# A change to a kernel

A Trainium2 kernel in raw Bass. Each change is traced through the code before it is run; then its result is given, and at the end why.

## The inputs

From the reference program:

~~~python
kernel_name = 'mk_macaron_d1_jaxref_r2_d80416'
_drawn_inputs = setup_inputs
def setup_inputs(seed: int=0):
    np.random.seed(seed)
    _w = jnp.asarray
    def _L0_attn_setup():
        import jax, jax.numpy as jnp
        import numpy as np
        BSZ, T, D, N, R = (2, 1024, 1024, 16, 128)
        key = jax.random.key(seed)
        ks = jax.random.split(key, 5)
        x = jax.random.normal(ks[0], (BSZ, T, D), dtype=jnp.float32)
        W_xproj = jax.random.normal(ks[1], (R + 2 * N, D), dtype=jnp.float32) * 0.02
        W_dt = jax.random.normal(ks[2], (D, R), dtype=jnp.float32) * 0.02
        b_dt = jnp.exp(jax.random.uniform(ks[3], (D,), minval=np.log(0.001), maxval=np.log(0.1)).astype(jnp.float32))
        A_log = jax.random.normal(ks[4], (D, N), dtype=jnp.float32) * 0.01
        D_param = jnp.ones((D,), dtype=jnp.float32)
        return {'x': x, 'W_xproj': W_xproj, 'W_dt': W_dt, 'b_dt': b_dt, 'A_log': A_log, 'D_param': D_param}
    _L0_attn_in = _L0_attn_setup()
    def _L0_ffn_setup():
        import jax, jax.numpy as jnp
        import numpy as np
        TOPK = 4
        key = jax.random.key(seed)
        k_x, k_a, k_b, k_w, k_bias = jax.random.split(key, 5)
        b, s, h, j, a, r = (4, 1024, 1024, 1024, 64, 16)
        x = jax.random.normal(k_x, (b, s, h), dtype=jnp.float32)
        A = jax.random.normal(k_a, (a, r, h), dtype=jnp.float32) * 0.02
        B = jax.random.normal(k_b, (a, j, r), dtype=jnp.float32) * 0.02
        W = jax.random.normal(k_w, (j, h), dtype=jnp.float32) * 0.02
        bias = jax.random.normal(k_bias, (j,), dtype=jnp.float32) * 0.02
        return {'x': x, 'A': A, 'B': B, 'W': W, 'bias': bias}
    _L0_ffn_in = _L0_ffn_setup()
    _d = {'L0_attn_x': _L0_attn_in['x'], 'L0_attn_W_xproj': _L0_attn_in['W_xproj'], 'L0_attn_W_dt': _L0_attn_in['W_dt'], 'L0_attn_b_dt': _L0_attn_in['b_dt'], 'L0_attn_A_log': _L0_attn_in['A_log'], 'L0_attn_D_param': _L0_attn_in['D_param'], 'L0_ffn_A': _L0_ffn_in['A'], 'L0_ffn_B': _L0_ffn_in['B'], 'L0_ffn_W': _L0_ffn_in['W'], 'L0_ffn_bias': _L0_ffn_in['bias']}
    _x0 = _d['L0_attn_x']
    _d['L0_attn_x'] = jax.random.normal(jax.random.fold_in(jax.random.key(seed), 1), (2, 2048, 1024), dtype=_x0.dtype)
    del _x0
    return _d
def setup_inputs(seed=0):
    import zlib
    import numpy as np
    out = dict(_drawn_inputs(seed))
    spreads = {'L0_attn_D_param': (1.0, 0.2)}
    factors = {'L0_attn_b_dt': 5.578, 'L0_attn_A_log': 8.0, 'L0_ffn_A': 3.11, 'L0_ffn_bias': 3.66}
    for name, (base, spread) in spreads.items():
        noise = np.random.default_rng([zlib.crc32(name.encode()), seed]).standard_normal(out[name].shape)
        drawn = base * np.exp(spread * noise) if base else spread * noise
        out[name] = jnp.asarray(drawn.astype(out[name].dtype))
    for name, factor in factors.items():
        out[name] = (out[name] * factor).astype(out[name].dtype)
    return out
~~~

## The kernel

This version passes the check below. Parts that the changes do not touch are left out, as marked.

~~~python
import concourse.bass as bass
from concourse import mybir
from contextlib import ExitStack
P = 128
NG = 32
TOPK = 4
EPS = 1e-5
X_SCALE = 1024.0
V_SCALE = 2.0 ** -21
NH = 4
NPR = 3
NXT = 3
# ... lines 13 to 18 left out
        self.u, self.kind, self.p, self.h = u, kind, u % 2, u // 2
# ... lines 20 to 23 left out
        self.after = None
        self.f1s, self.f2s, self.z_end = 0, 0, 0
def plan(NF, NCH, KD):
    NSL = NCH * NG + 3
    slot_unit, first = {}, 0
    for u in range(SCAN0, SCAN1):
        last = (u + 1 - SCAN0) * (NCH * NG) // (SCAN1 - SCAN0)
# ... lines 31 to 44 left out
    f1_at = [a.u for a in us if a.kind == 1]
    for n in range(NSL):
        us[slot_unit[n][0]].slots.append(n)
    NTL = NCH * KD
    prev = (0, 0)
    for t in range(NTL):
# ... lines 51 to 54 left out
        if t % KD == 0:
            f = f1_at[4 * (t // KD) + 3]
# ... lines 57 to 60 left out
    for a, b in zip(us, us[1:] + [None]):
        a.after = b
        f1s += a.kind == 1
        f2s += a.kind == 2
# ... lines 65 to 67 left out
def build(nc, x, AT, BT, WT, bias, WxT, WdtT, b_dt, A_log, D_par, out):
    f32, f16, bf16, i32 = mybir.dt.float32, mybir.dt.float16, mybir.dt.bfloat16, mybir.dt.int32
    ALU, ACT, AX = mybir.AluOpType, mybir.ActivationFunctionType, mybir.AxisListType
    RMAX = bass.bass_isa.ReduceOp.max
    BSZ, T, D = x.shape
    KD = D // P
    R16 = 16
    NE = AT.shape[1] // R16
    NS = 16
    NN = 4
    NJ = P // NN
# ... lines 79 to 81 left out
    NF = NTOK // P
    CT = 4 * P
    NCH = NTOK // CT
    CB = NCH // BSZ
    HF = D // 2
    KB = KD // 2
    NGRP = NCH * NG
    x_r = x.rearrange("b t d -> (b t) d")
    out_r = out.rearrange("b t d -> (b t) d")
    x2_d = nc.dram_tensor("x2_scratch", (NTOK, D), f32, kind="Internal").ap()
    xnT_d = nc.dram_tensor("xnT_scratch", (NTOK, D), f32, kind="Internal").ap()
# ... lines 93 to 98 stand in the diff
    dr_u = dr_d.rearrange("(u p) t -> p u t", p=P)
    US = plan(NF, NCH, KD)
    ctx = ExitStack()
    with ctx:
        def sb(name, shape, dt=f32):
            return ctx.enter_context(nc.sbuf_tensor(name, shape, dt))
        def sem(name):
            return ctx.enter_context(nc.semaphore(name))
        wA = sb("wA", [P, 2, KD, D], f16)
        wB = sb("wB", [P, 2, KD, D], f16)
        wW = sb("wW", [P, 2, KD, D], f16)
        wx = sb("wx", [P, KD, NX])
        wdt = sb("wdt", [RX, D])
        mreg = sb("mreg", [P, (4 * NH + 4 * NPR + 8 + NXT + 3) * CT])
        o = 0
        Hr = mreg[:, o:o + 4 * NH * CT].rearrange("p (g s t) -> p g s t", g=NH, s=4); o += 4 * NH * CT
        Dr = mreg[:, o:o + 2 * NPR * CT].rearrange("p (s t) -> p s t", s=2 * NPR); o += 2 * NPR * CT
        Ur = mreg[:, o:o + 2 * NPR * CT].rearrange("p (s t) -> p s t", s=2 * NPR); o += 2 * NPR * CT
        Br = mreg[:, o:o + 4 * CT].rearrange("p (s t) -> p s t", s=4); o += 4 * CT
        Cr = mreg[:, o:o + 4 * CT].rearrange("p (s t) -> p s t", s=4); o += 4 * CT
# ... lines 119 to 125 stand in the diff
        auxs3 = auxs[:, :].rearrange("p (k t) -> p k t", k=KD)
        xT = sb("xT", [P, 2, KD, P], f16)
        sel = sb("sel", [P, D])
        sel3 = sel[:, :].rearrange("p (a r) -> p a r", r=R16)
        un = sel[:, :].bitcast(f16).rearrange("p (c a r) -> p c a r", c=2, r=R16)
# ... lines 131 to 136 stand in the diff
        onesb = sb("onesb", [P, P], bf16)
        idf = sb("idf", [P, P])
        idh = sb("idh", [P, P], f16)
        Em = sb("Em", [P, NJ])
        nA = sb("nA", [P, P])
        hst = sb("hst", [P, P])
        bdt = sb("bdt", [P, KD])
        Dp = sb("Dp", [P, KD])
        n2 = sb("n2", [P, NE + 4])
        n2m = sb("n2m", [P, NE + 4])
# ... lines 147 to 153 stand in the diff
        lnb = {n: {k: sb(f"{n}_{k}", [P, w]) for k, w in
                   (("st", 12), ("mv", 2), ("ve", 1), ("r0", 1), ("t", 1), ("r", 1), ("nm", 1))} for n in ("ln1", "ln2")}
        def pb(name, shape, dt=f32):
            return ctx.enter_context(nc.psum_tensor(name, shape, dt))
        pv = pb("pv", [P, 2, HF])
        po = pb("po", [P, 2, HF])
        pt = pb("pt", [P, HF])
        pA = pb("pA", [P, 2, CT])
        py = pb("py", [P, CT])
        pth = (pt[:, :].bitcast(f16), pv[:, 0, :].bitcast(f16))
        ptn = (pv[:, 0, :], pt[:, :])
        pj = pv[:, 0, :]
# ... lines 166 to 174 stand in the diff
        s_stx = [sem(f"s_stx{n}") for n in range(2)]
        s_stn = sem("s_stn"); s_stp = sem("s_stp"); s_std = sem("s_std")
        s_mv = sem("s_mv"); s_xn = sem("s_xn")
        s_xT = sem("s_xT"); s_xhi = sem("s_xhi"); s_xlo = sem("s_xlo")
        s_vec = sem("s_vec"); s_sq = sem("s_sq"); s_n2 = sem("s_n2"); s_mk = sem("s_mk"); s_gm = sem("s_gm")
        s_u = sem("s_u"); s_uT = sem("s_uT"); s_uc = sem("s_uc")
        s_out = sem("s_out"); s_res = sem("s_res")
        s_mv2 = sem("s_mv2"); s_xn2 = sem("s_xn2")
        s_nT = sem("s_nT"); s_nc = sem("s_nc"); s_pj = sem("s_pj"); s_pc = sem("s_pc")
        s_yT = sem("s_yT"); s_ya = sem("s_ya")
        s_ldr = sem("s_ldr")
        s_ldb = [sem(f"s_ldb{n}") for n in range(4)]; s_ldc = [sem(f"s_ldc{n}") for n in range(4)]
        s_ldt = [sem(f"s_ldt{n}") for n in range(NXT)]; s_sty = [sem(f"s_sty{n}") for n in range(NXT)]
        s_ldd = [sem(f"s_ldd{n}") for n in range(NPR)]; s_ldu = [sem(f"s_ldu{n}") for n in range(NPR)]
        s_z = sem("s_z"); s_l = sem("s_l"); s_du = sem("s_du"); s_dc = sem("s_dc")
        s_dA = sem("s_dA"); s_sc = sem("s_sc"); s_sv = sem("s_sv"); s_bm = sem("s_bm"); s_cm = sem("s_cm")
        s_e = sem("s_e"); s_y = sem("s_y")
        block = ctx.enter_context(nc.Block())
        def column(i):
            return 16 * (i // 16 % KD) + i % 16
        def slot_of(a, n):
            return a.slots[n] if n < len(a.slots) else None
        def blocks_in(a):
            groups = [g for g in a.slots if g < NGRP]
# ... lines 199 to 219 stand in the diff
                if b.kind == 2:
                    row = b.v * P
                    sp.wait_ge(s_out, a.u * 2 + 2)
                    for n in range(NXT):
                        sp.wait_ge(s_sty[n], 16 * len(range(n, (b.v // 4 + 1) * KD, NXT)))
                    src = yT_d[row:row + P, :].rearrange("p (k t) -> p k t", t=P)
                    sp.dma_start(auxy, src).then_inc(s_ldy, 16)
            def load_x(b, a):
                sp.wait_ge(s_stx[b.p], b.h * 16)
                sp.wait_ge(s_xn2, a.f1s - (a.kind == 1))
                row = (b.w if b.kind == 1 else b.v) * P
                sp.dma_start(xin[:, b.p, :], (x_r if b.kind == 1 else x2_d)[row:row + P, :]).then_inc(s_ldx[b.p], 16)
            def pair_of(t, what, h):
                rows = dd_d[(2 * t + what) * P:(2 * t + what + 1) * P, :].rearrange("(j s) t -> j (s t)", s=4)
                return rows[:, 2 * h * CT:2 * (h + 1) * CT].unsqueeze(1).broadcast_to([NJ, NN, 2 * CT])
# ... lines 235 to 246 left out
            def spread_b(q, g):
                sp.wait_ge(s_stp, 32 * (4 * q + 4))
                sp.wait_ge(s_bm, 2 * max(NG * q - 4 + g + 1, 0) if q else 0)
                src = bc_d[NN * g:NN * (g + 1), q * CT:(q + 1) * CT].unsqueeze(0).broadcast_to([NJ, NN, CT])
                sp.dma_start(Br[:, g, :], src).then_inc(s_ldb[g], 16)
            def spread_c(q, g):
                sp.wait_ge(s_stp, 32 * (4 * q + 4))
                sp.wait_ge(s_cm, NG * q - 4 + g + 1 if q else 0)
                src = bc_d[NS + NN * g:NS + NN * (g + 1), q * CT:(q + 1) * CT].unsqueeze(0).broadcast_to([NJ, NN, CT])
                sp.dma_start(Cr[:, g, :], src).then_inc(s_ldc[g], 16)
            def load_ranks(q):
                sp.wait_ge(s_stp, 32 * (4 * q + 4))
                sp.wait_ge(s_z, KD * q)
                sp.dma_start(pieces(drT), dr_u[:, 4 * q:4 * q + 4, :]).then_inc(s_ldr, 16)
            def load_tile(t):
                q, k = t // KD, t % KD
# ... lines 263 to 267 left out
            def store_tile(t):
                q, k = t // KD, t % KD
                sp.wait_ge(s_y, t + 1)
                sp.dma_start(yT_u[:, 4 * q:4 * q + 4, k, :], pieces(xt[:, t % NXT, :])).then_inc(s_sty[t % NXT], 16)
            def slot(a, n):
                G = slot_of(a, n)
# ... lines 274 to 289 left out
            def unit(l, a, b):
                late = l if l and l.kind == 1 else None
# ... lines 292 to 296 left out
                if late:
                    sp.wait_ge(s_nc, late.w * 2 + 2)
                    sp.dma_start(xnT_d[late.w * P:(late.w + 1) * P, :], auxs[:, :]).then_inc(s_stn, 16)
# ... lines 300 to 317 left out
                dst = (x2_d if a.kind == 1 else out_r)[(a.w if a.kind == 1 else a.v) * P:, :][0:P, :]
                sp.dma_start(dst, xin[:, a.p, :]).then_inc(s_stx[a.p], 16)
# ... lines 320 to 323 left out
            for l, a in zip([None] + US, US):
# ... lines 325 to 328 left out
        def _(pool):
            pool.memset(idf[:, :], 0.0).then_inc(s_idz, 1)
            pool.memset(idh[:, :], 0.0).then_inc(s_idz, 1)
            pool.wait_ge(s_idz, 2)
            for m in (idf, idh):
# ... lines 334 to 342 stand in the diff
                pool.wait_ge(s_ldb[g], 16 * (G // NG + 1))
                b = Br[:, g, :].unsqueeze(1)
                pair = [(2 * t + h) % NPR for h in range(2)]
                if g in (1, 2) and pair[0] < pair[1]:
                    u = Ur[:, 2 * pair[0]:2 * pair[0] + 4, :]
                    pool.tensor_tensor(Hr[:, G % NH, :, :], u, b.broadcast_to([P, 4, CT]), ALU.mult).then_inc(s_bm, 2)
                    return
                for h in range(2):
                    pool.wait_ge(s_ldu[pair[h]], 16 * ((2 * t + h) // NPR + 1))
                    u = Ur[:, 2 * pair[h]:2 * pair[h] + 2, :]
                    pool.tensor_tensor(Hr[:, G % NH, 2 * h:2 * h + 2, :], u, b.broadcast_to([P, 2, CT]),
                                       ALU.mult).then_inc(s_bm, 1)
            def times_c(G):
                g = G % 4
                pool.wait_ge(s_sv, G + 1)
# ... lines 358 to 363 stand in the diff
                if G + 2 < NGRP:
                    times_b(G + 2)
                times_c(G)
        @block.tensor
        def _(pe):
            pe.wait_ge(s_id, 3)
            def blocks(dst, src, sem_done, idt):
                for k in range(KB):
                    last = nc.tensor.transpose(dst[:, k * P:(k + 1) * P], src(k), idt)
                last.then_inc(sem_done, 1)
            def product(dst, lhs, w, nb, third, first, stop):
                if third < 2:
                    for k in range(third * KB, (third + 1) * KB):
                        for wb in range(2):
                            last = nc.tensor.matmul(dst, lhs[:, 0, k, :], w[:, wb, k, nb * HF:(nb + 1) * HF],
                                                    start=(first and k == 0 and wb == 0), stop=False)
                else:
                    for k in range(KD):
                        last = nc.tensor.matmul(dst, lhs[:, 1, k, :], w[:, 0, k, nb * HF:(nb + 1) * HF],
                                                start=False, stop=(stop and k == KD - 1))
                return last
            def norm_blocks(b, half):
                if half == 0:
                    pe.wait_ge(s_xn, b.u + 1)
                pe.wait_ge(s_uc, max(b.u * 2 - half, 0))
                blocks(ptn[half], lambda k: xn[:, (half * KB + k) * P:(half * KB + k + 1) * P], s_xT, idf[:, :])
            def y_blocks(b, half):
                if half == 0:
                    pe.wait_ge(s_ldy, b.v * 16 + 16)
# ... lines 393 to 398 stand in the diff
                    pe.wait_ge(s_xlo, b.u * 2 + (1 if third == 0 else 2))
                last = product(pv[:, nb, :], xT, wA, nb, third, True, True)
# ... lines 401 to 406 stand in the diff
                product(po[:, nb, :], xT, wW, nb, third, False, False)
            def routed_blocks(a, part):
                pe.wait_ge(s_u, a.u * 2 + 1 + part)
                for k in range(KD):
# ... lines 411 to 416 stand in the diff
                if third == 2:
                    last.then_inc(s_out, 1)
            def scan_blocks(l, half):
                if half == 0:
                    pe.wait_ge(s_xn2, l.w + 1)
                else:
# ... lines 423 to 428 stand in the diff
                    for k in range(KD):
                        last = nc.tensor.matmul(pj[:, n * P:(n + 1) * P], wx[:, k, col:col + P], auxs3[:, k, :],
                                                start=(k == 0), stop=(k == KD - 1))
                last.then_inc(s_pj, 1)
            def z(a, pos):
# ... lines 434 to 436 left out
                q, k = t // KD, t % KD
# ... lines 438 to 442 left out
            def states(a, n):
                G = slot_of(a, n)
# ... lines 445 to 451 left out
                for s in range(4):
                    last = nc.tensor.matmul(py[32 * s:32 * s + 32, :], Em[:, :], Hr[:, G % NH, s, :],
                                            start=(g == 0), stop=(g == 3), tile_position=(0, 32 * s))
                last.then_inc(s_e, 1)
            def unit(l, a, b):
                late = l if l and l.kind == 1 else None
                y = b if b and b.kind == 2 else None
# ... lines 459 to 501 left out
                if b:
                    experts(b, 0, 0)
                if b:
                    experts(b, 0, 1)
                if b:
                    experts(b, 0, 2)
                if b:
                    pe.wait_ge(s_dc, a.z_end)
                    experts(b, 1, 0)
                if b:
                    experts(b, 1, 1)
# ... lines 513 to 540 stand in the diff
                nc.scalar.activation(t["ve"][:, :], t["mv"][:, 1:2], ACT.Identity, bias=cst[:, 0:1])
                nc.scalar.activation(t["nm"][:, :], t["mv"][:, 0:1], ACT.Identity, scale=-1.0)
                act.drain()
                nc.scalar.activation(t["r0"][:, :], t["r0"][:, :], ACT.Exp, scale=-0.5)
                act.drain()
                nc.scalar.activation(t["t"][:, :], t["ve"][:, :], ACT.Identity, scale=t["r0"][:, :])
                act.drain()
                nc.scalar.activation(t["t"][:, :], t["t"][:, :], ACT.Identity, scale=t["r0"][:, :])
                act.drain()
                scale = X_SCALE if scale_col == 1 else 1.0
                nc.scalar.activation(t["t"][:, :], t["t"][:, :], ACT.Identity, scale=-0.5 * scale,
                                     bias=cst[:, scale_col:scale_col + 1])
                act.drain()
                nc.scalar.activation(t["r"][:, :], t["t"][:, :], ACT.Identity, scale=t["r0"][:, :])
                act.drain()
                nc.scalar.activation(t["nm"][:, :], t["nm"][:, :], ACT.Identity, scale=t["r"][:, :])
                act.drain()
# ... lines 558 to 560 left out
            def normed(b, nT):
                act.wait_ge(s_nT, nT)
                nc.scalar.activation(xn[:, :], xin[:, b.p, :], ACT.Identity, scale=lnb["ln1"]["r"][:, :],
                                     bias=lnb["ln1"]["nm"][:, :]).then_inc(s_xn, 1)
            def high(b, half):
                act.wait_ge(s_xT, b.u * 2 + 1 + half)
                nc.scalar.activation(xT[:, 0, half * KB:(half + 1) * KB, :].rearrange("p k t -> p (k t)"), ptn[half],
                                     ACT.Copy).then_inc(s_xhi, 1)
            def squares(b, nb):
                act.wait_ge(s_vec, b.u * 2 + 1 + nb)
                if nb == 0:
                    act.wait_ge(s_uT, b.u * 2)
                nc.scalar.activation(sel[:, nb * HF:(nb + 1) * HF], pv[:, nb, :], ACT.Square).then_inc(s_sq, 1)
            def chosen(a):
                act.wait_ge(s_n2, a.u + 1)
                nc.scalar.activation(mask[:, :], n2m[:, 0:NE], ACT.Relu, scale=-1.0).then_inc(s_mk, 1)
            def routed_copy(a, part, y_done):
                act.wait_ge(s_uT, a.u * 2 + 1 + part)
                if part == 0:
                    act.wait_ge(s_yT, 2 * y_done)
                nc.scalar.activation(uT[:, part, :, :].rearrange("p k t -> p (k t)"), pth[part], ACT.Copy).then_inc(s_uc, 1)
            def normed2(a, xT_done):
# ... lines 583 to 585 left out
                nc.scalar.activation(xn[:, :], xin[:, a.p, :], ACT.Identity, scale=lnb["ln2"]["r"][:, :],
                                     bias=lnb["ln2"]["nm"][:, :]).then_inc(s_xn2, 1)
            def scan_input_copies(l, half):
# ... lines 589 to 591 left out
                nc.scalar.activation(auxs[:, half * HF:(half + 1) * HF], pt[:, :], ACT.Copy).then_inc(s_nc, 1)
            def projection_copies(l):
# ... lines 594 to 597 left out
                act.drain().then_inc(s_pc, 1)
            def magnitudes(a, pos):
# ... lines 600 to 602 left out
                k = t % KD
                act.wait_ge(s_z, t + 1)
                act.wait_ge(s_std, 32 * t)
                nc.scalar.activation(dd[:, 0, :], pz, ACT.Abs, bias=bdt[:, k:k + 1])
                nc.scalar.activation(dd[:, 1, :], pz, ACT.Relu, bias=bdt[:, k:k + 1])
            def softplus(a, pos):
# ... lines 609 to 611 left out
                act.drain()
                nc.scalar.activation(dd[:, 0, :], dd[:, 0, :], ACT.Exp, scale=-1.0)
                act.drain()
                nc.scalar.activation(pz, dd[:, 0, :], ACT.Ln, bias=1.0).then_inc(s_l, 1)
# ... lines 616 to 627 left out
            def decay(i):
# ... lines 629 to 634 left out
                nc.scalar.activation(pA[:, i % 2, :], Dr[:, 2 * (n % NPR) + i % 2, :], ACT.Exp, scale=nA[:, c:c + 1]).then_inc(s_dA, 1)
            def unit(l, a, b):
                late = l if l and l.kind == 1 else None
                first, count = blocks_in(a)
                def decays(lo, hi):
                    for i in range(lo, hi):
                        if count and i < count + 2:
                            decay(first + i)
                if a.u == SCAN0:
# ... lines 644 to 650 stand in the diff
                decays(2, 4)
                if late:
                    scan_input_copies(late, 1)
                decays(4, 5)
                magnitudes(a, 0)
# ... lines 656 to 662 left out
                routed_copy(a, 0, a.f2s + (b is not None and b.kind == 2))
# ... lines 664 to 669 left out
                if b:
                    normed(b, 2 * (a.f1s - (a.kind == 1)))
# ... lines 672 to 688 left out
                if a.kind == 1:
                    normed2(a, a.u * 2 + 4)
                decays(19, 20)
                if b:
                    squares(b, 0)
                decays(20, 22)
            act.wait_ge(s_eps, 1)
            prepare(US[0])
# ... lines 697 to 703 stand in the diff
        def _(dve):
            V = nc.vector
            V.memset(sc[:, :], 0.0)
            V.memset(brow[:, :], 0.0)
            V.memset(n2[:, NE:NE + 4], -1.0)
            V.memset(cst[:, 3:4], 0.0)
# ... lines 710 to 723 stand in the diff
                dve.drain()
                V.reciprocal(sc[:, 9:10], sc[:, 8:9])
# ... lines 726 to 779 stand in the diff
                    V.bn_stats(t["st"][:, 6 * n:6 * n + 6], src[:, n * HF:(n + 1) * HF])
                dve.drain()
                V.bn_aggr(t["mv"][:, :], t["st"][:, :]).then_inc(s_done, 1)
            def add_y(b, half):
                if half == 0:
                    dve.wait_ge(s_ldx[b.p], b.h * 16 + 16)
                dve.wait_ge(s_yT, b.v * 2 + 1 + half)
                dst = xin[:, b.p, half * HF:(half + 1) * HF]
                V.tensor_tensor(dst, pt[:, :], dst, ALU.add).then_inc(s_ya, 1)
            def unit_stats(b):
                if b.kind == 1:
                    dve.wait_ge(s_ldx[b.p], b.h * 16 + 16)
                else:
                    dve.drain()
                dve.wait_ge(s_xn, b.u)
                stats("ln1", xin[:, b.p, :], s_mv)
            def low_part(b, half):
                dve.wait_ge(s_xhi, b.u * 2 + 1 + half)
                hi = xT[:, 0, half * KB:(half + 1) * KB, :].rearrange("p k t -> p (k t)")
                lo = xT[:, 1, half * KB:(half + 1) * KB, :].rearrange("p k t -> p (k t)")
                V.tensor_tensor(lo, ptn[half], hi, ALU.subtract).then_inc(s_xlo, 1)
            def sums(a, nb):
                dve.wait_ge(s_sq, a.u * 2 + 1 + nb)
                V.tensor_reduce(n2[:, nb * NE // 2:(nb + 1) * NE // 2], sel3[:, nb * NE // 2:(nb + 1) * NE // 2, :],
                                AX.X, ALU.add)
            def choose(a):
                sums(a, 1)
                dve.drain()
                V.max(top[:, :], n2[:, 0:NE])
                dve.drain()
                V.memset(top[:, TOPK:8], -1.0)
                dve.drain()
                dve.wait_ge(s_mk, a.u)
                V.match_replace(out=n2m[:, :], in_to_replace=top[:, :], in_values=n2[:, :], imm_value=-1.0).then_inc(s_n2, 1)
            def gather(a):
                mask_b = mask[:, :].unsqueeze(2).broadcast_to([P, NE, R16])
                dve.wait_ge(s_mk, a.u + 1)
                V.tensor_tensor(sel3, pv[:, :, :].rearrange("p b (a r) -> p (b a) r", r=R16), mask_b,
                                ALU.mult).then_inc(s_gm, 1)
                dve.drain()
                V.tensor_reduce(pvs, sel[:, :].rearrange("p (a r) -> p r a", r=R16), AX.X, ALU.add)
                dve.drain()
                V.tensor_scalar(vh0[:, :], pvs, V_SCALE, None, ALU.mult)
                V.scalar_tensor_tensor(un[:, 0, :, :], mask_b, V_SCALE, pvs.unsqueeze(1).broadcast_to([P, NE, R16]),
                                       ALU.mult, ALU.mult).then_inc(s_u, 1)
                dve.drain()
                V.scalar_tensor_tensor(pvl, pvs, V_SCALE, vh0[:, :], ALU.mult, ALU.subtract)
                dve.drain()
                V.tensor_tensor(un[:, 1, :, :], mask_b, pvl.unsqueeze(1).broadcast_to([P, NE, R16]), ALU.mult).then_inc(s_u, 1)
            def result(a, nb):
                dve.wait_ge(s_out, a.u * 2 + 1 + nb)
                dst = xin[:, a.p, nb * HF:(nb + 1) * HF]
                V.scalar_tensor_tensor(dst, po[:, nb, :], sc[:, 3:4], dst, ALU.mult, ALU.add).then_inc(s_res, 1)
            def delta(a, pos):
# ... lines 834 to 837 left out
                V.tensor_tensor(pz, pz, dd[:, 1, :], ALU.add)
                dve.drain()
                dve.wait_ge(s_ldt[t % NXT], 16 * (t // NXT + 1))
                V.tensor_tensor(dd[:, 1, :], pz, xt[:, t % NXT, :], ALU.mult).then_inc(s_du, 1)
            def scan(i):
# ... lines 843 to 849 left out
                V.tensor_tensor_scan(h, pA[:, i % 2, :], h, before, ALU.mult, ALU.add).then_inc(s_sc, 1)
                if s == 3:
                    dve.drain()
                    V.tensor_reduce(hst[:, c - 3:c + 1], Hr[:, G % NH, :, CT - 1:CT], AX.X, ALU.add).then_inc(s_sv, 1)
            def sum_up(a, n):
# ... lines 855 to 859 left out
                V.scalar_tensor_tensor(xt[:, t % NXT, :], xt[:, t % NXT, :], Dp[:, t % KD:t % KD + 1], py[:, :],
                                       ALU.mult, ALU.add).then_inc(s_y, 1)
            def unit(l, a, b):
# ... lines 863 to 873 left out
                if b and b.kind == 2:
                    add_y(b, 0)
                scans(4, 6)
                if b and b.kind == 2:
# ... lines 878 to 893 left out
                delta(a, 2)
                if a.kind == 1:
                    dve.drain()
                    dve.wait_ge(s_xn2, a.w)
                    stats("ln2", xin[:, a.p, :], s_mv2)
# ... lines 899 to 908 stand in the diff
           L0_ffn_A, L0_ffn_B, L0_ffn_W, L0_ffn_bias):
    import numpy as np
    import concourse.bacc as bacc
    from concourse.bass_utils import run_bass_kernel_spmd
    c = np.ascontiguousarray
    x = np.asarray(L0_attn_x)
    D = x.shape[2]
    A, B, W = np.asarray(L0_ffn_A), np.asarray(L0_ffn_B), np.asarray(L0_ffn_W)
    blocks = D // P
    arrays = {
        "x": c(x),
# ... lines 920 to 926 stand in the diff
        "A_log": c(np.asarray(L0_attn_A_log).reshape(blocks, 4, 32, 4, 4).transpose(2, 4, 0, 3, 1).reshape(P, -1)),
        "D_par": c(np.asarray(L0_attn_D_param).reshape(blocks, P).T),
    }
    nc = bacc.Bacc("TRN2", target_bir_lowering=False, num_devices=1, dynamic_dma_scratch_size=1024)
    args = [nc.dram_tensor(n, a.shape, mybir.dt.from_np(a.dtype), kind="ExternalInput").ap() for n, a in arrays.items()]
    out = nc.dram_tensor("out", x.shape, mybir.dt.float32, kind="ExternalOutput").ap()
# ... lines 933 to 935 left out
~~~

## The check

Each version is built for the chip and then run in the instruction-level simulator with its race detector on. The run must end, and the outputs must be finite and agree with the reference within bounds. A version can fail by a data race, a semaphore race, a deadlock, NaN or inf, wrong values, a read of memory that it has not written, or a refusal by the build. The simulator fills memory that was never written with NaN and refuses most reads of bytes that still belong to an earlier tile.

## Change 1, to the kernel above

~~~diff
--- before.py
+++ after.py
@@ -93,6 +93,7 @@
     yT_d = nc.dram_tensor("yT_scratch", (NTOK, D), f32, kind="Internal").ap()
     dr_d = nc.dram_tensor("delta_rank_scratch", (NTOK, P), f32, kind="Internal").ap()
     bc_d = nc.dram_tensor("bc_scratch", (2 * NS, NTOK), f32, kind="Internal").ap()
+    bi_d = nc.dram_tensor("bias_scratch", (3, D), bf16, kind="Internal").ap()
     dd_d = nc.dram_tensor("delta_scratch", (NCH * D * 2, CT), f32, kind="Internal").ap()
     xnT_u = xnT_d.rearrange("(u p) (k t) -> p u k t", p=P, t=P)
     yT_u = yT_d.rearrange("(u p) (k t) -> p u k t", p=P, t=P)
@@ -119,7 +120,12 @@
         xt = mreg[:, o:o + NXT * CT].rearrange("p (s t) -> p s t", s=NXT); o += NXT * CT
         dd = mreg[:, o:o + 2 * CT].rearrange("p (s t) -> p s t", s=2); o += 2 * CT
         drT = mreg[:, o:o + CT]; o += CT
-        stage = [mreg[:, n * KD * D:(n + 1) * KD * D].rearrange("p (k n) -> p k n", k=KD) for n in range(2)]
+        NB5 = 5
+        pieces_of = mreg[:, 0:(2 * KD + NB5) * D].rearrange("p (c n) -> p c n", n=D)
+        stA = pieces_of[:, 0:KD, :]
+        stW = pieces_of[:, KD:2 * KD, :]
+        stB = pieces_of[:, 2 * KD:2 * KD + NB5, :]
+        stB2 = pieces_of[:, 0:KD - NB5, :]
         xin = sb("xin", [P, 2, D])
         xn = sb("xn", [P, D])
         auxs = sb("auxs", [P, D])
@@ -131,6 +137,9 @@
         un2 = sel[:, :].bitcast(f16).rearrange("p (c k q) -> p c k q", c=2, k=KD)
         uT = sb("uT", [P, 2, KD, P], f16)
         auxy = uT[:, :, :, :].rearrange("p c k t -> p (c k t)").bitcast(f32).rearrange("p (k t) -> p k t", k=KD)
+        bia = auxs[:, 0:KD]
+        bir = auxs[:, KD:2 * KD]
+        bi3 = auxs[:, 2 * KD:4 * KD].bitcast(bf16)[:, 0:3 * KD].rearrange("p (r k) -> p r k", r=3)
         drs = auxs[:, 0:P]
         bcs = auxs[:, P:2 * P]
         brow = sb("brow", [P, D], bf16)
@@ -147,7 +156,8 @@
         top = sb("top", [P, 8])
         mask = sb("mask", [P, NE])
         vh0 = sb("vh0", [P, R16], f16)
-        amx = sb("amx", [P, 4])
+        amx = sb("amx", [P, 12])
+        amm = sb("amm", [P, 4])
         amr = sb("amr", [P, 4])
         sc = sb("sc", [P, 16])
         cst = sb("cst", [P, 4])
@@ -166,9 +176,14 @@
         pvs = pv[:, 0, 0:R16]
         pvl = pv[:, 0, R16:2 * R16]
         pz = pv[:, 1, :]
-        s_wld = [sem(f"s_wld{n}") for n in range(3)]
+        s_ldA = [sem(f"s_ldA{n}") for n in range(KD // 2)]
+        s_ldW = [sem(f"s_ldW{n}") for n in range(KD // 2)]
+        s_ldB = [sem(f"s_ldB{n}") for n in range(4)]
+        s_hiA = sem("s_hiA"); s_hiB = sem("s_hiB"); s_hiW = sem("s_hiW")
+        s_loA = sem("s_loA"); s_loAp = sem("s_loAp"); s_loW = sem("s_loW"); s_loB = sem("s_loB"); s_loBp = sem("s_loBp")
+        s_bld = sem("s_bld"); s_bst = sem("s_bst"); s_bsc = sem("s_bsc")
         s_cst = sem("s_cst"); s_idz = sem("s_idz"); s_id = sem("s_id"); s_amx = sem("s_amx"); s_amr = sem("s_amr")
-        s_scl = sem("s_scl"); s_whi = sem("s_whi"); s_wlo = sem("s_wlo"); s_bp = sem("s_bp"); s_bmv = sem("s_bmv")
+        s_scl = sem("s_scl"); s_bp = sem("s_bp"); s_bmv = sem("s_bmv")
         s_nA = sem("s_nA"); s_set = sem("s_set"); s_eps = sem("s_eps")
         s_ldx = [sem(f"s_ldx{n}") for n in range(2)]
         s_ldy = sem("s_ldy")
@@ -199,21 +214,28 @@
             return (4 * groups[0], 4 * len(groups)) if groups else (0, 0)
         @block.sync
         def _(sp):
-            sp.dma_start(stage[0], AT.rearrange("(k p) n -> p k n", p=P)).then_inc(s_wld[0], 16)
-            sp.dma_start(stage[1], WT.rearrange("(k p) n -> p k n", p=P)).then_inc(s_wld[2], 16)
+            sp.dma_start(xin[:, 0, :], x_r[0:P, :]).then_inc(s_ldx[0], 16)
+            A_r, W_r, B_r = (w.rearrange("(k p) n -> p k n", p=P) for w in (AT, WT, BT))
+            for n in range(KD // 2):
+                sp.dma_start(stA[:, 2 * n:2 * n + 2, :], A_r[:, 2 * n:2 * n + 2, :]).then_inc(s_ldA[n], 16)
+            sp.dma_start(bia, bias).then_inc(s_bld, 16)
+            for n in range(KD // 2):
+                sp.dma_start(stW[:, 2 * n:2 * n + 2, :], W_r[:, 2 * n:2 * n + 2, :]).then_inc(s_ldW[n], 16)
+            for n in range(2):
+                sp.dma_start(stB[:, 2 * n:2 * n + 2, :], B_r[:, 2 * n:2 * n + 2, :]).then_inc(s_ldB[n], 16)
+            sp.dma_start(stB[:, 4:NB5, :], B_r[:, 4:NB5, :]).then_inc(s_ldB[2], 16)
+            sp.wait_ge(s_bp, 1)
+            sp.dma_start(bi_d.rearrange("r (p k) -> p r k", k=KD), bi3).then_inc(s_bst, 16)
+            sp.wait_ge(s_hiA, KD - NB5)
+            sp.wait_ge(s_loA, KD - NB5)
+            sp.dma_start(stB2, B_r[:, NB5:KD, :]).then_inc(s_ldB[3], 16)
             sp.dma_start(bdt[:, :], b_dt).then_inc(s_cst, 16)
             sp.dma_start(Dp[:, :], D_par).then_inc(s_cst, 16)
             sp.dma_start(nA[:, :], A_log).then_inc(s_cst, 16)
             sp.dma_start(wx[:, :, :], WxT.rearrange("(k p) n -> p k n", p=P)).then_inc(s_cst, 16)
             sp.dma_start(wdt[:, :], WdtT).then_inc(s_cst, 16)
-            sp.dma_start(uT[0:1, :, :, :].rearrange("p c k t -> p (c k t)").bitcast(f32), bias).then_inc(s_cst, 16)
-            sp.dma_start(xin[:, 0, :], x_r[0:P, :]).then_inc(s_ldx[0], 16)
-            sp.wait_ge(s_whi, 1)
-            sp.wait_ge(s_wlo, 1)
-            sp.dma_start(stage[0], BT.rearrange("(k p) n -> p k n", p=P)).then_inc(s_wld[1], 16)
-            sp.wait_ge(s_bp, 1)
-            for n in range(2):
-                sp.dma_start(brow[n + 1:n + 2, :], auxs[0:1, n * HF:(n + 1) * HF].bitcast(bf16)).then_inc(s_bmv, 16)
+            sp.wait_ge(s_bst, 16)
+            sp.dma_start(brow[0:3, :], bi_d).then_inc(s_bmv, 16)
             def pieces(a):
                 return a.rearrange("p (u t) -> p u t", t=P)
             def load_y(b, a):
@@ -334,9 +356,11 @@
                 pool.affine_select(out=m[:, :], in_=m[:, :], compare_op=ALU.not_equal, fill=1.0, base=0,
                                    pattern=[[-1, P]], channel_multiplier=1).then_inc(s_id, 1)
             pool.memset(onesb[:, :], 1.0).then_inc(s_id, 1)
-            for n in range(3):
-                pool.wait_ge(s_amx, n + 1)
-                pool.partition_all_reduce(amr[:, n:n + 1], amx[:, n:n + 1], P, RMAX).then_inc(s_amr, 1)
+            def largest(n):
+                pool.wait_ge(s_amx, (1, 3, 2)[n])
+                pool.partition_all_reduce(amr[:, n:n + 1], amm[:, n:n + 1], P, RMAX).then_inc(s_amr, 1)
+            def low(w, k, src, col):
+                return pool.scalar_tensor_tensor(w[:, 1, k, :], src, sc[:, col:col + 1], w[:, 0, k, :], ALU.mult, ALU.subtract)
             def times_b(G):
                 t, g = G // 4, G % 4
                 pool.wait_ge(s_e, max(G - NH + 1, 0))
@@ -358,6 +382,15 @@
                 pool.wait_ge(s_ldc[g], 16 * (G // NG + 1))
                 h = Hr[:, G % NH, :, :]
                 pool.tensor_tensor(h, h, Cr[:, g, :].unsqueeze(1).broadcast_to([P, 4, CT]), ALU.mult).then_inc(s_cm, 1)
+            largest(0)
+            for k in range(KD - NB5, KD):
+                pool.wait_ge(s_hiA, k + 1)
+                low(wA, k, stA[:, k, :], 0).then_inc(s_loAp, 1)
+            largest(2)
+            largest(1)
+            for k in range(KB, KD):
+                pool.wait_ge(s_hiB, k + 1)
+                low(wB, k, stB[:, k, :] if k < NB5 else stB2[:, k - NB5, :], 1).then_inc(s_loBp, 1)
             times_b(0)
             times_b(1)
             for G in range(NGRP):
@@ -393,6 +426,42 @@
                 else:
                     pe.wait_ge(s_ya, b.v * 2 + 1)
                 blocks(pt, lambda k: auxy[:, half * KB + k, :], s_yT, idf[:, :])
+            def first_experts(b):
+                for k in range(KD):
+                    pe.wait_ge(s_hiA, k + 1)
+                    if k == 0:
+                        pe.wait_ge(s_xhi, 2)
+                    for nb in range(2):
+                        nc.tensor.matmul(pv[:, nb, :], xT[:, 0, k, :], wA[:, 0, k, nb * HF:(nb + 1) * HF],
+                                         start=(k == 0), stop=False)
+                pe.wait_ge(s_xlo, 2)
+                for k in range(KD):
+                    for nb in range(2):
+                        nc.tensor.matmul(pv[:, nb, :], xT[:, 1, k, :], wA[:, 0, k, nb * HF:(nb + 1) * HF],
+                                         start=False, stop=False)
+                pe.wait_ge(s_loA, KD - NB5)
+                for nb in range(2):
+                    for k in range(KD):
+                        if k >= KD - NB5:
+                            pe.wait_ge(s_loAp, k + 1 - (KD - NB5))
+                        last = nc.tensor.matmul(pv[:, nb, :], xT[:, 0, k, :], wA[:, 1, k, nb * HF:(nb + 1) * HF],
+                                                start=False, stop=(k == KD - 1))
+                    last.then_inc(s_vec, 1)
+            def first_base(a):
+                pe.wait_ge(s_bsc, 1)
+                for nb in range(2):
+                    nc.tensor.matmul(po[:, nb, :], onesb[:, :], brow[:, nb * HF:(nb + 1) * HF], start=True, stop=False)
+                for k in range(KD):
+                    pe.wait_ge(s_hiW, k + 1)
+                    for part in range(2):
+                        for nb in range(2):
+                            nc.tensor.matmul(po[:, nb, :], xT[:, part, k, :], wW[:, 0, k, nb * HF:(nb + 1) * HF],
+                                             start=False, stop=False)
+                for k in range(KD):
+                    pe.wait_ge(s_loW, k + 1)
+                    for nb in range(2):
+                        nc.tensor.matmul(po[:, nb, :], xT[:, 0, k, :], wW[:, 1, k, nb * HF:(nb + 1) * HF],
+                                         start=False, stop=False)
             def experts(b, nb, third):
                 if nb == 0 and third != 1:
                     pe.wait_ge(s_xhi, b.u * 2 + 2)
@@ -401,6 +470,10 @@
                 if third == 2:
                     last.then_inc(s_vec, 1)
             def base(a, nb, third):
+                if a.u == 0:
+                    if nb == 0 and third == 0:
+                        first_base(a)
+                    return
                 if third == 0:
                     pe.wait_ge(s_res, max(a.u * 2 - 1 + nb, 0))
                     nc.tensor.matmul(po[:, nb, :], onesb[:, :], brow[:, nb * HF:(nb + 1) * HF], start=True, stop=False)
@@ -411,6 +484,12 @@
                     last = nc.tensor.transpose(pth[part][:, k * P:(k + 1) * P], un2[:, part, k, :], idh[:, :])
                 last.then_inc(s_uT, 1)
             def routed(a, nb, third):
+                if a.u == 0 and nb == 0 and third == 0:
+                    pe.wait_ge(s_hiB, KB)
+                    pe.wait_ge(s_loB, KB)
+                elif a.u == 0 and nb == 0 and third == 1:
+                    pe.wait_ge(s_hiB, KD)
+                    pe.wait_ge(s_loBp, KD - KB)
                 if nb == 0 and third != 1:
                     pe.wait_ge(s_uc, a.u * 2 + (1 if third == 0 else 2))
                 last = product(po[:, nb, :], uT, wB, nb, third, False, True)
@@ -423,6 +502,9 @@
                     pe.wait_ge(s_nc, l.w * 2 + 1)
                 blocks(pt, lambda k: xn[:, (half * KB + k) * P:(half * KB + k + 1) * P], s_nT, idf[:, :])
             def scan_products(a, l):
+                if l.w == 0:
+                    pe.wait_ge(s_cst, 16 * 5)
+                    pe.wait_ge(s_set, 1)
                 pe.wait_ge(s_nc, l.w * 2 + 2)
                 pe.wait_ge(s_u, a.u * 2 + 2)
                 for n, col in enumerate((0, NX - P)):
@@ -513,28 +595,16 @@
                 if b:
                     experts(b, 1, 2)
                 states(a, 4)
-            pe.wait_ge(s_cst, 16 * 6)
-            pe.wait_ge(s_wlo, 3)
-            pe.wait_ge(s_whi, 3)
-            pe.wait_ge(s_bmv, 32)
-            pe.wait_ge(s_set, 1)
             norm_blocks(US[0], 0)
             norm_blocks(US[0], 1)
-            for nb in range(2):
-                for third in range(3):
-                    experts(US[0], nb, third)
+            first_experts(US[0])
             for l, a in zip([None] + US, US):
                 unit(l, a, a.after)
         @block.scalar
         def _(act):
             act.preload_act_table_set("natural_log_exp_and_others")
-            for n, (w, st, col) in enumerate(((wA, 0, 0), (wB, 0, 1), (wW, 1, 2))):
-                act.wait_ge(s_scl, 1 if n == 0 else 2)
-                for k in range(KD):
-                    last = nc.scalar.activation(w[:, 0, k, :], stage[st][:, k, :], ACT.Identity, scale=sc[:, col:col + 1])
-                last.then_inc(s_whi, 1)
-            act.wait_ge(s_cst, 16 * 6)
-            nc.scalar.activation(nA[:, :], nA[:, :], ACT.Exp).then_inc(s_nA, 1)
+            def weight(w, k, src, col, s_hi):
+                nc.scalar.activation(w[:, 0, k, :], src, ACT.Identity, scale=sc[:, col:col + 1]).then_inc(s_hi, 1)
             def refine(ln, scale_col):
                 t = lnb[ln]
                 nc.scalar.activation(t["r0"][:, :], t["mv"][:, 1:2], ACT.Ln, bias=cst[:, 0:1])
@@ -644,7 +714,8 @@
                     act.wait_ge(s_set, 1)
                     decay(0)
                     decay(1)
-                squares(a, 1)
+                if a.u:
+                    squares(a, 1)
                 chosen(a)
                 if late:
                     scan_input_copies(late, 0)
@@ -697,7 +768,18 @@
             normed(US[0], 0)
             high(US[0], 0)
             high(US[0], 1)
+            act.wait_ge(s_scl, 1)
+            for k in range(KD):
+                weight(wA, k, stA[:, k, :], 0, s_hiA)
+            act.wait_ge(s_scl, 2)
+            for k in range(KD):
+                weight(wW, k, stW[:, k, :], 2, s_hiW)
             squares(US[0], 0)
+            squares(US[0], 1)
+            for k in range(KD):
+                weight(wB, k, stB[:, k, :] if k < NB5 else stB2[:, k - NB5, :], 1, s_hiB)
+            act.wait_ge(s_cst, 16 * 5)
+            nc.scalar.activation(nA[:, :], nA[:, :], ACT.Exp).then_inc(s_nA, 1)
             for l, a in zip([None] + US, US):
                 unit(l, a, a.after)
         @block.vector
@@ -710,14 +792,16 @@
             V.memset(cst[:, 0:1], EPS)
             V.memset(cst[:, 1:2], 1.5 * X_SCALE)
             V.memset(cst[:, 2:3], 1.5).then_inc(s_eps, 1)
-            order = ((0, 0, 0), (1, 0, 1), (2, 1, 2))
             dve.drain()
-            def largest(n, st, ld):
-                dve.wait_ge(s_wld[ld], 16)
-                V.tensor_reduce(amx[:, n:n + 1], stage[st].rearrange("p k n -> p (k n)"), AX.X, ALU.max,
-                                apply_absolute_value=True).then_inc(s_amx, 1)
+            def largest(n, piece, src, ld):
+                dve.wait_ge(ld, 16)
+                V.tensor_reduce(amx[:, 4 * n + piece:4 * n + piece + 1], src.rearrange("p k n -> p (k n)"), AX.X, ALU.max,
+                                apply_absolute_value=True)
+            def largest_of(n):
+                dve.drain()
+                V.tensor_reduce(amm[:, n:n + 1], amx[:, 4 * n:4 * n + 4], AX.X, ALU.max).then_inc(s_amx, 1)
             def power(n):
-                dve.wait_ge(s_amr, n + 1)
+                dve.wait_ge(s_amr, (1, 3, 2)[n])
                 V.tensor_scalar(sc[:, 8:9].bitcast(i32), amr[:, n:n + 1].bitcast(i32), 0x7F800000, None, ALU.bitwise_and)
                 dve.drain()
                 V.tensor_scalar(sc[:, 8:9], sc[:, 8:9], 2.0 ** -40, 2.0 ** 40, ALU.max, ALU.min)
@@ -726,54 +810,9 @@
                 dve.drain()
                 V.tensor_scalar(sc[:, 4 + n:5 + n], sc[:, 9:10], 2.0 ** 13, None, ALU.mult)
                 dve.drain()
-            def low(w, st, col, n):
-                dve.wait_ge(s_whi, n + 1)
-                for k in range(KD):
-                    last = V.scalar_tensor_tensor(w[:, 1, k, :], stage[st][:, k, :], sc[:, col:col + 1], w[:, 0, k, :],
-                                                  ALU.mult, ALU.subtract)
-                last.then_inc(s_wlo, 1)
-            largest(*order[0])
-            power(0)
-            V.tensor_copy(sc[:, 0:1], sc[:, 4:5]).then_inc(s_scl, 1)
-            low(wA, 0, 0, 0)
-            largest(*order[1])
-            largest(*order[2])
-            power(1)
-            power(2)
-            V.tensor_tensor(sc[:, 10:11], sc[:, 4:5], sc[:, 5:6], ALU.mult)
-            dve.drain()
-            V.tensor_scalar(sc[:, 10:11], sc[:, 10:11], 2.0 ** -7, None, ALU.mult)
-            V.tensor_scalar(sc[:, 11:12], sc[:, 6:7], X_SCALE, None, ALU.mult)
-            dve.drain()
-            V.tensor_tensor(sc[:, 12:13], sc[:, 10:11], sc[:, 11:12], ALU.min)
-            V.reciprocal(sc[:, 13:14], sc[:, 4:5])
-            dve.drain()
-            V.tensor_scalar(sc[:, 1:2], sc[:, 12:13], sc[:, 13:14], 2.0 ** 7, ALU.mult, ALU.mult)
-            V.reciprocal(sc[:, 14:15], sc[:, 12:13])
-            V.tensor_scalar(sc[:, 2:3], sc[:, 12:13], 1.0 / X_SCALE, None, ALU.mult).then_inc(s_scl, 1)
-            dve.drain()
-            V.tensor_scalar(sc[:, 3:4], sc[:, 14:15], 0.5, None, ALU.mult)
-            dve.wait_ge(s_cst, 16 * 6)
-            brw = uT[0:1, :, :, :].rearrange("p c k t -> p (c k t)").bitcast(f32)
-            b2, b3 = (auxs[0:1, n * HF:(n + 1) * HF].bitcast(bf16) for n in range(2))
-            V.tensor_scalar(xn[0:1, :], brw, sc[0:1, 12:13], None, ALU.mult)
-            dve.drain()
-            V.tensor_copy(brow[0:1, :], xn[0:1, :])
-            dve.drain()
-            V.tensor_tensor(xn[0:1, :], xn[0:1, :], brow[0:1, :], ALU.subtract)
-            dve.drain()
-            V.tensor_copy(b2, xn[0:1, :])
-            dve.drain()
-            V.tensor_tensor(xn[0:1, :], xn[0:1, :], b2, ALU.subtract)
-            dve.drain()
-            V.tensor_copy(b3, xn[0:1, :]).then_inc(s_bp, 1)
-            low(wB, 0, 1, 1)
-            low(wW, 1, 2, 2)
-            dve.wait_ge(s_id, 2)
-            V.tensor_reduce(Em[:, :], idf[:, :].rearrange("p (j n) -> p j n", n=NN), AX.X, ALU.add)
-            dve.wait_ge(s_nA, 1)
-            V.tensor_scalar(nA[:, :], nA[:, :], -1.0, None, ALU.mult)
-            dve.drain().then_inc(s_set, 1)
+            def low(w, k, src, col, s_hi):
+                dve.wait_ge(s_hi, k + 1)
+                return V.scalar_tensor_tensor(w[:, 1, k, :], src, sc[:, col:col + 1], w[:, 0, k, :], ALU.mult, ALU.subtract)
             def stats(ln, src, s_done):
                 t = lnb[ln]
                 for n in range(2):
@@ -899,10 +938,65 @@
                 scans(17, 20)
                 if b:
                     sums(b, 0)
+            def combine():
+                V.tensor_tensor(sc[:, 10:11], sc[:, 4:5], sc[:, 5:6], ALU.mult)
+                dve.drain()
+                V.tensor_scalar(sc[:, 10:11], sc[:, 10:11], 2.0 ** -7, None, ALU.mult)
+                V.tensor_scalar(sc[:, 11:12], sc[:, 6:7], X_SCALE, None, ALU.mult)
+                dve.drain()
+                V.tensor_tensor(sc[:, 12:13], sc[:, 10:11], sc[:, 11:12], ALU.min)
+                V.reciprocal(sc[:, 13:14], sc[:, 4:5])
+                dve.drain()
+                V.tensor_scalar(sc[:, 1:2], sc[:, 12:13], sc[:, 13:14], 2.0 ** 7, ALU.mult, ALU.mult)
+                V.reciprocal(sc[:, 14:15], sc[:, 12:13])
+                V.tensor_scalar(sc[:, 2:3], sc[:, 12:13], 1.0 / X_SCALE, None, ALU.mult).then_inc(s_scl, 1)
+                dve.drain()
+                V.tensor_scalar(sc[:, 3:4], sc[:, 14:15], 0.5, None, ALU.mult)
+            def split_bias():
+                dve.wait_ge(s_bld, 16)
+                V.tensor_copy(bi3[:, 0, :], bia)
+                dve.drain()
+                V.tensor_tensor(bir, bia, bi3[:, 0, :], ALU.subtract)
+                dve.drain()
+                V.tensor_copy(bi3[:, 1, :], bir)
+                dve.drain()
+                V.tensor_tensor(bir, bir, bi3[:, 1, :], ALU.subtract)
+                dve.drain()
+                V.tensor_copy(bi3[:, 2, :], bir).then_inc(s_bp, 1)
             unit_stats(US[0])
+            for n in range(KD // 2):
+                largest(0, n, stA[:, 2 * n:2 * n + 2, :], s_ldA[n])
+            largest_of(0)
+            split_bias()
+            power(0)
+            V.tensor_copy(sc[:, 0:1], sc[:, 4:5]).then_inc(s_scl, 1)
             low_part(US[0], 0)
             low_part(US[0], 1)
+            for k in range(KD - NB5):
+                low(wA, k, stA[:, k, :], 0, s_hiA).then_inc(s_loA, 1)
+            for n in range(KD // 2):
+                largest(2, n, stW[:, 2 * n:2 * n + 2, :], s_ldW[n])
+            largest_of(2)
+            for n in range(2):
+                largest(1, n, stB[:, 2 * n:2 * n + 2, :], s_ldB[n])
+            largest(1, 2, stB[:, 4:NB5, :], s_ldB[2])
+            largest(1, 3, stB2, s_ldB[3])
+            largest_of(1)
+            power(2)
+            power(1)
+            combine()
+            dve.wait_ge(s_bmv, 16)
+            V.tensor_scalar(brow[0:3, :], brow[0:3, :], sc[0:3, 12:13], None, ALU.mult).then_inc(s_bsc, 1)
+            for k in range(KD):
+                low(wW, k, stW[:, k, :], 2, s_hiW).then_inc(s_loW, 1)
             sums(US[0], 0)
+            for k in range(KB):
+                low(wB, k, stB[:, k, :], 1, s_hiB).then_inc(s_loB, 1)
+            dve.wait_ge(s_id, 2)
+            V.tensor_reduce(Em[:, :], idf[:, :].rearrange("p (j n) -> p j n", n=NN), AX.X, ALU.add)
+            dve.wait_ge(s_nA, 1)
+            V.tensor_scalar(nA[:, :], nA[:, :], -1.0, None, ALU.mult)
+            dve.drain().then_inc(s_set, 1)
             for l, a in zip([None] + US, US):
                 unit(l, a, a.after)
 def kernel(L0_attn_x, L0_attn_W_xproj, L0_attn_W_dt, L0_attn_b_dt, L0_attn_A_log, L0_attn_D_param,
@@ -920,7 +1014,7 @@
         "AT": c(A.reshape(-1, D).T),
         "BT": c(B.transpose(0, 2, 1).reshape(-1, B.shape[1])),
         "WT": c(W.T),
-        "bias": c(np.asarray(L0_ffn_bias).reshape(1, -1)),
+        "bias": c(np.asarray(L0_ffn_bias).reshape(P, -1)),
         "WxT": c(np.asarray(L0_attn_W_xproj).T),
         "WdtT": c(np.asarray(L0_attn_W_dt).T),
         "b_dt": c(np.asarray(L0_attn_b_dt).reshape(blocks, P).T),
~~~

### Trace

1. The diff, hunk by hunk.
- New DRAM `bi_d` (3, D) bf16.
- `stage` becomes `pieces_of` in `mreg`: `stA`, `stW`, `stB`, and `stB2` over the front of `stA`.
- `bia`, `bir`, `bi3` inside `auxs`. `amx` goes to 12 columns; `amm` is new.
- Semaphores: `s_wld`, `s_whi`, `s_wlo` go; per-piece load, hi and lo ones arrive, with `s_bld`, `s_bst`, `s_bsc`.
- SP: piecewise loads, bias round trip through `bi_d`, `stB2` reload.
- Pool: reductions in order 0, 2, 1, and part of the low weights (`s_loAp`, `s_loBp`).
- PE: `first_experts` (banks `pv`) and `first_base` (banks `po`); new waits in `routed` and `scan_products`; the preamble waits are removed.
- ACT: weights converted after `high`; `squares(US[0], 1)` moves to the preamble.
- DVE: piecewise maxima, `combine`, `split_bias`, reordered preamble.
- Host: bias is reshaped to (P, 8).

2. Sizes. D = 1024, KD = 8. `mreg` has (16+12+8+3+3)*512 = 21504 columns, and `pieces_of` takes (16+5)*1024 = 21504, an exact fit. `stB` is columns 16384..21503, `stB2` is columns 0..3071 (pieces 0..2 of A). `bi3` needs 24 bf16, 12 words of the 16 in `auxs[:, 16:32]`. The new columns are a few bytes.

3. Maxima. n=0 writes `amx` 0..3, n=2 writes 8..11, and n=1 writes 4..7 through pieces 0, 1, 2, 3. All four are written before each `largest_of`, which drains first. `s_amx` reaches 1, 2, 3 for weights 0, 2, 1; Pool waits `(1, 3, 2)[n]` and runs 0, 2, 1. `s_amr` then counts the same way, and `power(2)` waits 2, `power(1)` waits 3. The counts agree.

4. Can `stB2` overwrite live A data? SP waits `s_hiA` >= 3 and `s_loA` >= 3. ACT has then read pieces 0..2, and DVE has done its low parts of k = 0..2. The maxima of those pieces came earlier and fed `s_amx`. Pool reads only k = 3..7. Closed.

5. Is there a cycle around `stB2`? `largest(1, 3, ...)` needs `s_ldB[3]`, which needs `s_loA` 3, issued earlier by DVE, and `s_hiA` 3, issued by ACT after `s_scl` 1. `s_scl` 1 needs `power(0)`, which needs Pool's `largest(0)`. SP also waits `s_bp`, raised by `split_bias` before `power(0)` with only `s_bld` needed. Pool's low A for k = 3..7 waits only `s_hiA` up to 8 before its next reduction. No cycle.
Next, ACT waits `s_scl` 2, raised in `combine`, before `squares`. DVE reaches `sums(US[0], 0)` after low W, and needs `s_sq` 1, which ACT gives after hiW 8 and `s_vec` 1. PE gives `s_vec` from `first_experts`, needing only A weights and xT. PE then waits `s_bsc` in `first_base`, raised before DVE's W loop. No cycle among the printed waits.

6. Bias. Element n = 8p+k sits at `bia[p, k]`; the store uses `"r (p k) -> p r k"` with k = 8, giving row r, column 8p+k. SP waits `s_bst` 16 before reading `bi_d`, as the Trainium skill's page "DMA: Bandwidth & Descriptors" requires of a DMA that reads what another wrote. The `brow` memset precedes `s_bp` on DVE with drains between, so the load into rows 0..2 follows it. Scaling by `sc[0:3, 12:13]`, a power of two, is exact in bf16. PE waits `s_bsc`. Each source of `split_bias` is drained. Closed.

7. Low weights on Pool. The operands are all in SBUF, the scalar is a [P,1] pointer, and the `sc` columns are ordered through `s_scl`, ACT and `s_hiA`/`s_hiB`. PE waits `s_loA` 3 and then `s_loAp` 1..5 for k = 3..7; for B, `s_loB` 4 with `s_hiB` 4, then `s_loBp` 4 with `s_hiB` 8. The counts match.

8. PSUM banks in the first unit. `ptn = (pv[:, 0, :], pt[:, :])`. The transposes of half 0 therefore land in `pv` bank 0, and two engines read them: ACT in `high(US[0], 0)`, and DVE in `low_part(US[0], 0)` through `V.tensor_tensor(lo, ptn[half], hi, ALU.subtract).then_inc(s_xlo, 1)`. `first_experts` then writes the same bank with `nc.tensor.matmul(pv[:, nb, :], ..., start=(k == 0), ...)`, at nb = 0, k = 0. What holds that write back?

9. Before it, PE executes `pe.wait_ge(s_hiA, 1)` and `pe.wait_ge(s_xhi, 2)`. The second covers ACT's reads. For DVE's read the completion count is `s_xlo`, and the first wait on it in this function is `pe.wait_ge(s_xlo, 2)`, after all sixteen hi-by-hi matmuls. The old preamble went through `experts`, where `pe.wait_ge(s_xlo, b.u * 2 + (1 if third == 0 else 2))` stands before `product`: at third 0 it waited 1, exactly the completion of the read of bank 0.

10. Does `s_hiA` order it indirectly? `s_hiA` 1 comes from ACT's `weight(wA, 0, ...)` after `act.wait_ge(s_scl, 1)`. DVE raises `s_scl` on `V.tensor_copy(sc[:, 0:1], sc[:, 4:5])`, and `low_part(US[0], 0)` is the next DVE work after that. The chain is copy, then ACT weight, then matmul on one side, and copy, then low_part on the other; the two branches meet only at `s_xlo` 2. Pool contributes nothing to the k = 0 write, and `s_xT` and `s_xn` precede the read. So nothing orders DVE's read of `pv[:, 0, :]` with PE's write.

11. Would timing save it? By "VectorE: DVE Perf Modes" a PSUM-source operation over 512 fp32 takes on the order of 0.65 us, while ACT's 1024-element conversion takes about 1 us, so the read may well finish first in a nominal run. That is duration, not an edge. The Trainium skill's PSUM page says a TensorE write and a VectorE read in the same bank and quadrant raise `PSUM_COLLISION` and must be guarded by semaphore. If the matmul came first, the low part would also be computed from products. Half 1 reads `pt`, which `first_experts` does not write.

12. Remaining places. `squares(US[0], 1)` writes the upper half of `sel` after `s_vec` 2 and is skipped in unit 0, so `s_sq` still counts 2. `first_base` waits `s_hiW` and `s_loW` per k; its `xT` parts are complete since PE already passed `s_xlo` 2. `s_cst` now totals 5*16 = 80, matching both waits. The `mreg` rings are loaded behind store counts such as `s_stp` that follow the preamble; some of those lines are left out.

13. Weighing: counts, sizes and progress hold. One fault stands: the matmul at k = 0, nb = 0 of `first_experts` overwrites `pv` bank 0 without a wait on `s_xlo` 1. The missing edge is there on every schedule, though damaged values need an unfavourable timing. The forecast is a race report on `pv` between DVE's `low_part` and PE's first expert matmul. The remaining chance of a pass lies in a detector that sees only overlap in time.

Verdict before the run: it fails with a data race (chance of passing: 21 in 100).

### Result

The version was refused by the build.

~~~text
ValueError: I-2035: Engine Pool is invalid for TensorScalarPtr instruction. Must be DVE. A scalar_tensor_tensor runs only on the Vector engine (DVE), and the compiler refuses the program. Use nc.vector.scalar_tensor_tensor
  line 1027, in kernel: build(nc, *args, out)
  line 350, in build: @block.gpsimd
  line 388, in _: low(wA, k, stA[:, k, :], 0).then_inc(s_loAp, 1)
  line 363, in low: return pool.scalar_tensor_tensor(w[:, 1, k, :], src, sc[:, col:col + 1], w[:, 0, k, :], ALU.mult, ALU.subtract)
~~~

## Trying a fix

The build refuses the `TensorScalarPtr` instruction on engine Pool: `scalar_tensor_tensor` is a DVE instruction. Line 363 is the `return` in Pool's new `low`, and line 388 is its first call, for `wA`. The five calls for A and the four for `wB` meet the same refusal, so step 7 checked operands and counts but not the engine. This repair keeps these nine low parts on Pool in a form it takes. `times_b` and `times_c` show `tensor_tensor` with a broadcast operand there. A multiply by the broadcast `sc` column, in place over `src`, then a subtraction of the high part gives the same value, since the scale is a power of two. The subtraction needs a counted wait on the multiply. The missing `s_xlo` wait of steps 9 and 10 is mended too: it would be the next fault.

~~~diff
--- before.py
+++ after.py
@@ -182,5 +182,5 @@
         s_hiA = sem("s_hiA"); s_hiB = sem("s_hiB"); s_hiW = sem("s_hiW")
         s_loA = sem("s_loA"); s_loAp = sem("s_loAp"); s_loW = sem("s_loW"); s_loB = sem("s_loB"); s_loBp = sem("s_loBp")
-        s_bld = sem("s_bld"); s_bst = sem("s_bst"); s_bsc = sem("s_bsc")
+        s_bld = sem("s_bld"); s_bst = sem("s_bst"); s_bsc = sem("s_bsc"); s_lom = sem("s_lom")
         s_cst = sem("s_cst"); s_idz = sem("s_idz"); s_id = sem("s_id"); s_amx = sem("s_amx"); s_amr = sem("s_amr")
         s_scl = sem("s_scl"); s_bp = sem("s_bp"); s_bmv = sem("s_bmv")
@@ -360,6 +360,8 @@
                 pool.wait_ge(s_amx, (1, 3, 2)[n])
                 pool.partition_all_reduce(amr[:, n:n + 1], amm[:, n:n + 1], P, RMAX).then_inc(s_amr, 1)
-            def low(w, k, src, col):
-                return pool.scalar_tensor_tensor(w[:, 1, k, :], src, sc[:, col:col + 1], w[:, 0, k, :], ALU.mult, ALU.subtract)
+            def low(w, k, src, col, count):
+                pool.tensor_tensor(src, src, sc[:, col:col + 1].broadcast_to([P, D]), ALU.mult).then_inc(s_lom, 1)
+                pool.wait_ge(s_lom, count)
+                return pool.tensor_tensor(w[:, 1, k, :], src, w[:, 0, k, :], ALU.subtract)
             def times_b(G):
                 t, g = G // 4, G % 4
@@ -386,10 +388,10 @@
             for k in range(KD - NB5, KD):
                 pool.wait_ge(s_hiA, k + 1)
-                low(wA, k, stA[:, k, :], 0).then_inc(s_loAp, 1)
+                low(wA, k, stA[:, k, :], 0, k - (KD - NB5) + 1).then_inc(s_loAp, 1)
             largest(2)
             largest(1)
             for k in range(KB, KD):
                 pool.wait_ge(s_hiB, k + 1)
-                low(wB, k, stB[:, k, :] if k < NB5 else stB2[:, k - NB5, :], 1).then_inc(s_loBp, 1)
+                low(wB, k, stB[:, k, :] if k < NB5 else stB2[:, k - NB5, :], 1, NB5 + k - KB + 1).then_inc(s_loBp, 1)
             times_b(0)
             times_b(1)
@@ -432,4 +434,5 @@
                     if k == 0:
                         pe.wait_ge(s_xhi, 2)
+                        pe.wait_ge(s_xlo, 1)
                     for nb in range(2):
                         nc.tensor.matmul(pv[:, nb, :], xT[:, 0, k, :], wA[:, 0, k, nb * HF:(nb + 1) * HF],
~~~

Pool now issues only `tensor_tensor` for the low parts. `s_lom` counts 1 to 5 for A and 6 to 9 for B. The in-place writes follow ACT's read through `s_hiA` or `s_hiB` and the maxima through `s_amx`; DVE's low parts use other pieces. The wait for `s_xlo` 1 holds bank 0 and closes no cycle. The risks are Pool's mixed f32 and f16 operands, the two-dimensional broadcast, and a race in left-out lines. A pass is more likely than not. Chance of passing: 77 in 100.

The patched version passed the check.

The pass confirms that Pool takes the two `tensor_tensor` forms with a broadcast scale and mixed f32 and f16 operands. The patch cures the refusal and keeps all nine low parts on Pool, with a second instruction for each piece. The added `s_xlo` wait orders the first matmul into `pv` bank 0 after DVE's read of that bank. No run tested that wait alone, so "it would be the next fault" is not shown. The patched version was not run on a chip.

## Why change 1 failed

The build's message gives the deciding rule: an instruction must be legal on the engine that issues it, whatever its operands, and `scalar_tensor_tensor` is legal on DVE alone. Before the change every low part of the weights was built by `V.scalar_tensor_tensor` inside the DVE block, so the engine was legal.

On a chip. The build refuses this version, so no program exists and nothing reaches a chip.

The trace in hindsight. Step 7 passed the line that the build refuses: "The operands are all in SBUF, the scalar is a [P,1] pointer". It checked memory and scalar form and assumed that Pool accepts the operation. The printed code shows all other `scalar_tensor_tensor` calls on `V`, and Pool issuing `tensor_tensor`, `memset`, `affine_select` and a reduction. That pattern should have raised the question; the rule itself appears in the message.

Steps 8 to 10 found that the first matmul into `pv[:, 0, :]` has no wait on `s_xlo` 1. That reading agrees with the code, and the patched version adds the wait. The refused build was never simulated, and the patched version mends both places at once, so no run shows the race report that was forecast. Step 13's "One fault stands" is false, since the illegal engine is another, and its forecast failed because a refusal by the build comes before any race report.

Steps 4 and 5, on the reload of `stB2` and on progress, hold, and the patched version ran to its end with the same loads.

To carry over. When a change moves an instruction to another engine, check that the engine accepts that instruction, apart from operand memory and shapes. On this build `scalar_tensor_tensor` belongs to DVE alone, while Pool takes `tensor_tensor`.
